# A change to a kernel

A Trainium2 kernel in raw Bass. Each change is traced through the code before it is run; then its result is given, and at the end why.

## The inputs

From the reference program:

~~~python
kernel_name = 'mk_seq_preln_d1_jaxref_r4_13ca23'
~~~

The reference program's inputs, by name, type and shape:

~~~text
L0_attn_x: float32 [8, 512, 256]
L0_attn_wq: float32 [256, 256]
L0_attn_wk: float32 [256, 256]
L0_attn_wv: float32 [256, 256]
L0_attn_wo: float32 [256, 256]
L0_attn_wg1: float32 [256, 128]
L0_attn_wg2: float32 [128, 256]
L0_attn_norm_w: float32 [256]
L0_ffn_centroids: float32 [8, 256]
L0_ffn_ln_g: float32 [8, 256]
L0_ffn_ln_b: float32 [8, 256]
L0_ffn_w1: float32 [8, 1024, 256]
L0_ffn_b1: float32 [8, 1024]
L0_ffn_w2: float32 [8, 256, 1024]
L0_ffn_b2: float32 [8, 256]
~~~

## The kernel

This version passes the check below. Parts that the changes do not touch are left out, as marked.

~~~python
from contextlib import ExitStack
from collections import namedtuple
import numpy as np
import concourse.bass as bass
from concourse import mybir
ALU = mybir.AluOpType
ACT = mybir.ActivationFunctionType
F32 = mybir.dt.float32
BF16 = mybir.dt.bfloat16
F32R = mybir.dt.float32r
I32 = mybir.dt.int32
U8 = mybir.dt.uint8
AX_X = mybir.AxisListType.X
P = 128
EPS = 1e-5
Step = namedtuple("Step", "half par of")
def before(s, n):
    v = s.par - n
    return Step(s.half + v // s.of, v % s.of, s.of)
def number(s):
    return s.half * s.of + s.par
def need(eng, sem, per, s, k):
    base = per * s.par + k + 1
    if not isinstance(s.half, int):
        eng.wait_ge(sem, s.half * (s.of * per) + base)
    elif s.of * per * s.half + base > 1:
        eng.wait_ge(sem, s.of * per * s.half + base)
def start_at_one(eng, sems):
    for s in sems:
        eng.sem_inc(s, 1)
def build_program(nc, x, wq, wk, wv, wo, wg1, wg2, norm_w, centroids_t, ln_g, ln_b, w1_t, b1, w2_t, b2, out):
    NSEQ, T, D = x.shape
    G1 = wg1.shape[1]
    E = b2.shape[0]
    F = w1_t.shape[1] // (E * (D // P))
    TJ = T // P
    DC = D // P
    H = D // P
    NCH = H * TJ
    FC = F // P
# ... lines 41 to 47 left out
    RW = 2 * D + 1
    SKIP = 2 * N
    SLOTS = 4
    PAIRS = NCH // 2
# ... lines 52 to 64 stand in the diff
        arena = sb("arena", [P, ARENA], F32)
        class Layout:
            def __init__(self, at, end):
                self.at, self.end = at, end
            def take(self, n):
                self.at += n
                assert self.at <= self.end, (self.at, self.end)
                return arena[:, self.at - n:self.at]
            def take_rounded(self, name, n):
                self.take(n)
                return nc.alloc_sbuf_tensor_at(name, [P, n], F32R, offset=arena_at + 4 * (self.at - n))[:, :]
        lay = Layout(0, PHASE1_AB)
        x_sb = [lay.take(TJ * D) for _ in range(2)]
# ... lines 78 to 82 left out
        kq = [lay.take(2 * H * T) for _ in range(2)]
        decay = [lay.take(2 * H * T) for _ in range(2)]
        v_sb = [lay.take(TJ * D) for _ in range(2)]
        gate = [lay.take(TJ * D) for _ in range(2)]
        attn_t = [lay.take(NCH * P) for _ in range(2)]
# ... lines 88 to 94 left out
        lay = Layout(PHASE1_AB, ARENA)
        o_sb = lay.take(TJ * D)
        o_t = lay.take(DC * T)
        x_res = lay.take(TJ * D)
        x1 = lay.take(TJ * D)
        xn2 = lay.take(TJ * D)
        xn2_t = lay.take(DC * T)
# ... lines 102 to 117 stand in the diff
        is_max = lay2.take(WIDE)
        first = lay2.take(NT)
        onehot = lay2.take(WIDE)
        count_e = lay2.take(WIDE)
# ... lines 122 to 139 left out
        k_mix = [sb(f"k_mix{i}", [P, PAIRS * P], F32)[:, :] for i in range(2)]
        b2_sb = Layout(max(lay2.at, lay3.at), ARENA).take(E * D)
        ident = sb("ident", [P, P], F32)
        ones = sb("ones", [P, P], F32)
        masks = sb("masks", [P, LEVELS * NCH * HALF], U8)
        y_out = [k_mix[i // 2][:, i % 2 * D:(i % 2 + 1) * D] for i in range(SLOTS)]
# ... lines 146 to 149 left out
        norm_col = sb("norm_col", [P, DC], F32)
        cent_sb = sb("cent_sb", [P, DC * E], F32)
        g_col = sb("g_col", [P, E * DC], F32)
        b_col = sb("b_col", [P, E * DC], F32)
        b1_col = sb("b1_col", [P, E * FC], F32)
        aff = sb("aff", [P, NT * E], F32)
        iota_e = sb("iota_e", [P, E], F32)
        iota_t = sb("iota_t", [P, TS], F32)
        iota_p = sb("iota_p", [P, 1], F32)
        minus_half = sb("minus_half", [P, TJ], F32)
        tile_expert = sb("tile_expert", [P, TS], I32)
        take_idx = sb("take_idx", [P, TS], I32)
        put_idx = sb("put_idx", [P, TS], I32)
        take_now = sb("take_now", [P, SLOTS], I32)
        put_now = sb("put_now", [P, SLOTS], I32)
        aff_best = sb("aff_best", [P, TJ], F32)
        stat = {n: sb(f"{n}_stat", [P, TJ, 6], F32) for n in "xouz"}
        mom = {n: sb(f"{n}_mom", [P, TJ, 2], F32) for n in "xouz"}
        var_eps = {n: sb(f"{n}_vareps", [P, TJ], F32) for n in "xouz"}
        rstd = {n: sb(f"{n}_rstd", [P, TJ], F32) for n in "xouz"}
        shift = {n: sb(f"{n}_shift", [P, TJ], F32) for n in "xouz"}
        bank_a = [ctx.enter_context(nc.psum_tensor(f"bank_a{i}", [P, 512], F32)) for i in range(2)]
        bank_l = [ctx.enter_context(nc.psum_tensor(f"bank_l{i}", [P, 512], F32)) for i in range(2)]
        bank_b = [ctx.enter_context(nc.psum_tensor(f"bank_b{i}", [P, 512], F32)) for i in range(2)]
        bank_c = [ctx.enter_context(nc.psum_tensor(f"bank_c{i}", [P, 512], F32)) for i in range(2)]
        s_x = [sem(f"x_loaded{i}") for i in range(2)]
        s_xres = sem("xres_loaded")
        s_row_out = sem("rows_stored")
        s_wqk = sem("wqk_loaded")
# ... lines 179 to 186 stand in the diff
        s_held = sem("wait_held")
        s_wo = sem("wo_scaled")
        s_stat = {n: sem(f"{n}_stats") for n in "xouz"}
        s_mom = {n: sem(f"{n}_moments") for n in "xouz"}
        s_ve = {n: sem(f"{n}_var_eps") for n in "xouz"}
        s_rstd = {n: sem(f"{n}_rstd_ready") for n in "xouz"}
        s_shift = {n: sem(f"{n}_shift_ready") for n in "xouz"}
        s_xn = sem("xn_ready")
        s_tp = sem("xn_transposed")
        s_xnt = sem("xnt_ready")
        s_kz = sem("kz_done")
        s_k = sem("k_ready")
        s_f = sem("f_ready")
        s_f0 = sem("decay0_ready")
        s_qz = sem("qz_done")
        s_qs = sem("q_sigmoid_ready")
        s_q = sem("q_ready")
        s_g1z = sem("g1z_done")
        s_g1 = sem("g1_ready")
        s_vz = sem("vz_done")
        s_v = sem("v_ready")
        s_gz = sem("gatez_done")
        s_gate = sem("gate_ready")
        s_qk = sem("qk_ready")
        s_tree = sem("decay_tree")
        s_q0 = sem("q0_ready")
        s_dz = sem("diag_summed")
        s_at0 = sem("attn_diag_set")
        s_lev = sem("level_scores")
        s_up = sem("level_update")
        s_mix = sem("keys_mixed")
        s_pick = sem("level_picked")
        s_k7 = sem("k_transposed")
        s_kt = sem("k_tok_ready")
# ... lines 221 to 224 left out
        s_on = sem("on_ready")
        s_ot = sem("on_transposed")
        s_ont = sem("ont_ready")
        s_y = sem("proj_done")
        s_x1 = sem("x1_ready")
        s_xn2 = sem("xn2_ready")
        s_t2 = sem("xn2_transposed")
        s_xn2t = sem("xn2t_ready")
        s_affz = sem("aff_done")
        s_best = sem("best_ready")
        s_aff = sem("aff_ready")
        s_alpha = sem("alpha_ready")
        s_base = sem("base_ready")
        s_zn = sem("zn_ready")
# ... lines 239 to 243 left out
        s_idx = sem("indices_ready")
        s_take = sem("take_idx_ready")
        s_rows = [sem(f"rows_gathered{i}") for i in range(SLOTS)]
        s_zt = sem("z_transposed")
# ... lines 248 to 256 stand in the diff
        s_yb = sem("y_biased")
        s_yo = sem("y_ready")
        s_put = sem("put_idx_ready")
        s_out = [sem(f"rows_out{i}") for i in range(SLOTS)]
# ... lines 261 to 270 left out
        def strided(base, at, *dims):
            return bass.AP(base.tensor, base.offset + at, [list(base.ap[0]), *[list(d) for d in dims]])
# ... lines 273 to 298 left out
        def split_chunks(ap):
            return ap.rearrange("p (m two s) -> p m two s", two=2, s=P)
        x_t = x.rearrange("b (j p) d -> b p j d", p=P)
        rows_t = rows.rearrange("(b j p) r -> b p j r", p=P, j=TJ)
        def seq_rows(ap, s):
            if isinstance(s.half, int):
                return ap[number(s)]
            return ap[bass.ds(number(s), 1)].squeeze(0)
        def need_apart(eng, sem, per, s, k):
            need(eng, sem, per, s, k)
            eng.sem_inc(s_held, 1)
        def column(buf, t):
            if isinstance(t.half, int):
                return buf[:, number(t):number(t) + 1]
            return buf[:, bass.ds(number(t), 1)]
        def aff_of(c):
            if isinstance(c.half, int):
                return aff[:, number(c) * TJ * E:(number(c) + 1) * TJ * E]
            return aff[:, bass.ds(number(c) * (TJ * E), TJ * E)]
        def expert_of(t):
            if isinstance(t.half, int):
                return tile_expert[0:1, number(t):number(t) + 1]
# ... lines 321 to 333 stand in the diff
                a = Step(i // 2, i % 2, 2)
                step(a if i < NSEQ else None, before(a, 1) if 0 < i <= NSEQ else None, before(a, 2) if i > 1 else None,
                     before(a, -1) if i + 1 < NSEQ else None)
            for i in range(2):
                at(i)
            with eng.Fori(1, NSEQ // 2 - 1) as half:
                for par in range(2):
                    a = Step(half, par, 2)
                    step(a, before(a, 1), before(a, 2), before(a, -1))
            for i in range(NSEQ - 2, NSEQ + 2):
                at(i)
        def rounds(eng, turn):
            for i in range(SLOTS):
                turn(Step(0, i, SLOTS))
            with eng.Fori(1, LAST - 1) as r:
                for i in range(SLOTS):
                    turn(Step(r, i, SLOTS))
            for i in range((LAST - 1) * SLOTS, TILES):
                turn(Step(i // SLOTS, i % SLOTS, SLOTS))
        def exists(t):
# ... lines 354 to 359 stand in the diff
            sp.dma_start(wq_sb.rearrange("p (c n) -> p c n", c=DC), wq.rearrange("(c p) n -> p c n", p=P)).then_inc(s_wqk, 16)
            sp.dma_start(tiles(x_sb[1]), x_t[1]).then_inc(s_x[1], 16)
            sp.dma_start(wo_sb.rearrange("p (c n) -> p c n", c=DC), wo.rearrange("(c p) n -> p c n", p=P)).then_inc(s_wo_in, 16)
            sp.dma_start(norm_col[:, :], norm_w).then_inc(s_wo_in, 16)
            sp.dma_start(cent_sb[:, :], centroids_t).then_inc(s_small, 16)
# ... lines 365 to 372 stand in the diff
                    sp.dma_start(tiles(x_sb[nxt.par]), seq_rows(x_t, nxt)).then_inc(s_x[nxt.par], 16)
                if b is not None:
                    need_apart(sp, s_x1, 2, b, 0)
                    sp.dma_start(tiles(x_res), seq_rows(x_t, b)).then_inc(s_xres, 16)
                if c is not None:
                    need_apart(sp, s_zn, TJ, c, TJ)
                    need_apart(sp, s_base, 1, c, 1)
                    need_apart(sp, s_alpha, 1, c, 1)
                    sp.dma_start(seq_rows(rows_t, c), tiles(row_sb, RW)).then_inc(s_row_out, 16)
# ... lines 382 to 397 stand in the diff
                made += 1
                ins.then_inc(s_setup, 1)
                pool.wait_ge(s_setup, made)
            own(pool.memset(ident[:, :], 0.0))
# ... lines 402 to 425 left out
            def norm(n, s):
                need_apart(pool, s_mom[n], TJ, s, TJ)
                pool.tensor_scalar(var_eps[n][:, :], mom[n][:, :, 1], EPS, None, ALU.add).then_inc(s_ve[n], 1)
                need(pool, s_ve[n], 1, s, 1)
                pool.tensor_tensor(rstd[n][:, :], var_eps[n][:, :], minus_half[:, :], ALU.pow).then_inc(s_rstd[n], 1)
            def step(a, b, c, nxt):
                if c is not None:
                    need(pool, s_on, TJ, c, 0)
                    norm("o", c)
                if a is not None:
                    dec = decay[a.par]
                    need(pool, s_f0, H, a, H)
                    need(pool, s_state, 5, before(a, 2), 5)
                    for l in range(1, LEVELS + 1):
                        if l > 1:
                            need(pool, s_tree, LEVELS, a, l - 1)
                        two = tree(dec, l - 1).rearrange("p (n two) -> p n two", two=2)
                        pool.tensor_tensor(tree(dec, l), two[:, :, 0], two[:, :, 1], ALU.mult).then_inc(s_tree, 1)
# ... lines 444 to 446 left out
                if a is not None:
# ... lines 448 to 450 left out
                    pool.tensor_tensor(split_chunks(qk), split_chunks(q_raw), keys(kq[a.par]), ALU.mult).then_inc(s_qk, 1)
                    need(pool, s_o, 2, before(a, 2), 2)
                    pool.tensor_tensor(queries(kq[a.par]), q_raw.rearrange("p (m s) -> p m s", s=2 * P),
                                       tree(dec, 0).rearrange("p (m s) -> p m s", s=2 * P), ALU.mult).then_inc(s_q0, 1)
                if nxt is not None:
                    need(pool, s_xn, TJ, nxt, 0)
                    norm("x", nxt)
                if c is not None:
                    need(pool, s_zn, TJ, c, 0)
                    norm("z", c)
                    need(pool, s_xn2, TJ, c, TJ)
                    pool.wait_ge(s_row_out, number(c) * 16 + 16)
                    pool.tensor_tensor(tiles(row_sb, RW)[:, :, D:2 * D], tiles(x1), tiles(xn2), ALU.add).then_inc(s_base, 1)
            norm("x", Step(0, 0, 2))
            make_masks()
            pipeline(pool, step)
            pool.wait_ge(s_aff, NSEQ + 1)
# ... lines 468 to 477 left out
            pool.wait_ge(s_idx, 3)
            def gather(t):
                p = t.par
                need(pool, s_yo, 1, before(t, SLOTS), 1)
                pool.tensor_copy(take_now[:, p:p + 1], column(take_idx, t)).then_inc(s_take, 1)
                need_apart(pool, s_take, 1, t, 1)
                pool.indirect_dma_start(out=gathered[p], out_offset=None, in_=rows,
                                        in_offset=bass.IndirectOffsetOnAxis(ap=take_now[:, p:p + 1], axis=0)).then_inc(s_rows[p], 16)
            def scatter(t):
                p = t.par
                if not isinstance(t.half, int) or t.half > 0:
                    pool.wait_ge(s_out[p], t.half * 16)
                pool.tensor_copy(put_now[:, p:p + 1], column(put_idx, t)).then_inc(s_put, 1)
                need_apart(pool, s_put, 1, t, 1)
                need_apart(pool, s_yo, 1, t, 1)
                pool.indirect_dma_start(out=out, out_offset=bass.IndirectOffsetOnAxis(ap=put_now[:, p:p + 1], axis=0),
# ... lines 494 to 503 stand in the diff
            rounds(pool, turn)
            for p in range(SLOTS):
# ... lines 506 to 512 stand in the diff
            def copy(dst, src):
                return act.activation(dst, src, ACT.Copy)
            def mix(b, l, h):
                need(act, s_lev, H * LEVELS, b, H * (l - 1) + h + 1 if l > 0 else 0)
                if l == 0:
                    need(act, s_k, H, b, h + 1)
                for odd in range(2):
                    if l > 0:
                        need(act, s_up, 2 * H * LEVELS, b, 2 * (H * (l - 1) + h) + odd + 1)
                    copy(mixed_to(k_mix[l % 2], h, l, odd), mixed_from(kq[b.par], h, l, odd)).then_inc(s_mix, 1)
            def normed(n, dst, src, s, j, done):
                act.activation(dst, tiles(src)[:, j], ACT.Identity, bias=shift[n][:, j:j + 1],
                               scale=rstd[n][:, j:j + 1]).then_inc(done, 1)
            def x_norm(a):
                need(act, s_shift["x"], 1, a, 1)
                need(act, s_tp, DC, a, 0)
                for j in range(TJ):
                    normed("x", tiles(xn)[:, j], x_sb[a.par], a, j, s_xn)
            def xn_copy(a, i):
# ... lines 532 to 534 left out
                copy(xn_t[:, i * T:(i + 1) * T], bank_a[i][:, :]).then_inc(s_xnt, 1)
            def k_sigmoid(a, h):
                need(act, s_kz, H, a, h + 1)
                if h == 0:
                    need(act, s_k7, 1, before(a, 2), 1)
                act.activation(keys(kq[a.par], h), split_chunks(bank_a[h][:, :]), ACT.Sigmoid).then_inc(s_k, 1)
            def one_minus_k(a, h):
                if h == 0:
                    need(act, s_up, 2 * H * LEVELS, before(a, 2), 2 * H * LEVELS)
                need(act, s_k, H, a, h + 1)
                act.activation(split_chunks(tree(decay[a.par], 0)[:, h * T:(h + 1) * T]), keys(kq[a.par], h), ACT.Copy,
                               bias=1.0, scale=-1.0).then_inc(s_f, 1)
            def q_sigmoid(a, h):
                need(act, s_qz, H, a, h + 1)
                if h == 0:
                    need(act, s_qk, 1, a, 0)
                    need(act, s_q0, 1, a, 0)
                act.activation(q_raw[:, h * T:(h + 1) * T], bank_a[h][:, :], ACT.Sigmoid).then_inc(s_qs, 1)
# ... lines 553 to 555 left out
            def o_copy(c, i):
# ... lines 557 to 559 left out
                copy(o_t[:, i * T:(i + 1) * T], bank_c[i][:, :]).then_inc(s_ont, 1)
            def g1_copy(a):
                need(act, s_g1z, 1, a, 1)
                copy(g1_t, bank_a[0][:, :]).then_inc(s_g1, 1)
            def k_tok_copies(b):
                need(act, s_k7, 1, b, 1)
                need(act, s_kv, 2, b, 0)
                copy(k_tok[:, 0:512], bank_b[0][:, :]).then_inc(s_kt, 1)
                copy(k_tok[:, 512:768], bank_b[1][:, 0:256]).then_inc(s_kt, 1)
            def xn2_norm(c):
                need(act, s_shift["u"], 1, c, 1)
                need(act, s_base, 1, c, 0)
                need(act, s_stat["z"], TJ, c, 0)
                need(act, s_t2, DC, c, 0)
                for j in range(TJ):
                    normed("u", tiles(xn2)[:, j], x1, c, j, s_xn2)
            def xn2_copies(c):
                need(act, s_affz, 1, c, 0)
                for i in range(DC):
                    need(act, s_t2, DC, c, i + 1)
                    copy(xn2_t[:, i * T:(i + 1) * T], bank_c[i][:, :]).then_inc(s_xn2t, 1)
            def v_copy(a, i):
                if i == 0:
                    need(act, s_o, 2, before(a, 2), 2)
                need(act, s_vz, 2, a, i + 1)
                copy(v_sb[a.par][:, i * 512:(i + 1) * 512], bank_a[1 - i][:, :]).then_inc(s_v, 1)
            def gate_sigmoid(a, i):
                if i == 0:
                    need(act, s_og, 2, before(a, 2), 2)
                need(act, s_gz, 2, a, i + 1)
                act.activation(gate[a.par][:, i * 512:(i + 1) * 512], bank_a[1 - i][:, :], ACT.Sigmoid).then_inc(s_gate, 1)
            def affinities(c):
                need(act, s_affz, 1, c, 1)
                need(act, s_best, 1, c, 1)
                copy(aff_of(c), bank_c[0][:, 0:TJ * E]).then_inc(s_aff, 1)
                act.activation(tiles(row_sb, RW)[:, :, 2 * D], aff_best[:, :], ACT.Sigmoid).then_inc(s_alpha, 1)
            def zn_norm(c):
                need(act, s_shift["z"], 1, c, 1)
                act.wait_ge(s_row_out, number(c) * 16 + 16)
                for j in range(TJ):
                    normed("z", tiles(row_sb, RW)[:, j, 0:D], xn2, c, j, s_zn)
            def step(a, b, c, nxt):
# ... lines 602 to 610 stand in the diff
                of(b, mix, 2, 1)
                of(c, o_norm, 0)
                of(c, o_norm, 1)
                of(b, mix, 3, 0)
# ... lines 615 to 625 left out
                for l in (5, 6):
                    for h in range(H):
                        of(b, mix, l, h)
                of(a, q_sigmoid, 1)
# ... lines 630 to 645 stand in the diff
            act.wait_ge(s_idx, 3)
            def gains(t):
                e = act.value_load(expert_of(t), min_val=0, max_val=E - 1)
                need(act, s_zt, 1, t, 1)
                need(act, s_h, 2, before(t, 2), 2)
# ... lines 651 to 667 stand in the diff
                    need(act, s_hb, 2, t, i + 1)
                    w = slice(i * F // 2, (i + 1) * F // 2)
# ... lines 670 to 698 stand in the diff
            start_at_one(pe, [s_tp, s_kz, s_qz, s_g1z, s_vz, s_gz, s_dz, s_lev, s_k7, s_kv, s_o, s_ot, s_y, s_t2, s_affz, s_zt, s_h, s_ye])
            def level(b, l, h):
                buf = kq[b.par]
                if l == 0:
                    need(pe, s_q0, 1, b, 1)
                need(pe, s_mix, 2 * H * LEVELS, b, 2 * (H * l + h + 1))
                need(pe, s_pick, 2 * LEVELS, b, 2 * max(l - 1, 0))
                for m in range(h * PAIRS // H, (h + 1) * PAIRS // H):
                    bank = bank_l[l % 2][:, m * P:(m + 1) * P].rearrange("p (two n h) -> p two n h", two=2, h=2 ** l)
                    ins = pe.matmul(bank, k_mix[l % 2][:, m * P:(m + 1) * P], level_queries(buf, m, l), start=True, stop=True)
                ins.then_inc(s_lev, 1)
            def transposes(a, i):
                need(pe, s_xn, TJ, a, TJ)
                need(pe, s_at0, H, a, 0)
                for j in range(TJ):
                    m = pe.transpose(bank_a[i][:, j * P:(j + 1) * P], tiles(xn)[:, j, i * P:(i + 1) * P], ident[:, :])
# ... lines 715 to 718 left out
            def k_proj(a, h, i):
                need(pe, s_xnt, DC, a, max(h, i) + 1)
                m = channels(wk_sb, D, h, bank_a[h], i)
                if i == DC - 1:
                    m.then_inc(s_kz, 1)
            def q_proj(a, h, i):
                need(pe, s_k, H, a, h + 1)
                m = channels(wq_sb, D, h, bank_a[h], i)
                if i == DC - 1:
                    m.then_inc(s_qz, 1)
            def g1_proj(a, i):
                need(pe, s_q, H, a, 1)
                m = channels(wg1_sb, G1, 0, bank_a[0], i)
                if i == DC - 1:
                    m.then_inc(s_g1z, 1)
            def v_proj(a, half):
                if half == 0:
                    need(pe, s_q, H, a, 2)
                else:
                    need(pe, s_g1, 1, a, 1)
                for j in range(2):
                    for i in range(DC):
                        t0 = i * T + (2 * half + j) * P
# ... lines 742 to 744 left out
            def gate_proj(a, half):
                need(pe, s_g1, 1, a, 1)
                need(pe, s_v, 2, a, half + 1)
                for j in range(2):
                    t0 = (2 * half + j) * P
                    m = pe.matmul(bank_a[1 - half][:, j * D:(j + 1) * D], g1_t[:, t0:t0 + P], wg2_sb[:, :], start=True, stop=True)
                m.then_inc(s_gz, 1)
            def diagonal(a, h):
                need(pe, s_qk, 1, a, 1)
                need(pe, s_gate, 2, a, h + 1)
                pe.matmul(bank_a[1 - h][:, :], ones[:, :], qk[:, h * T:(h + 1) * T], start=True, stop=True).then_inc(s_dz, 1)
# ... lines 756 to 776 left out
            def outputs(b, half, between=None):
                need(pe, s_pick, 2 * LEVELS, b, 2 * LEVELS)
                need(pe, s_state, 5, b, 5)
                for c in (2 * half, 2 * half + 1):
                    for h in range(H):
                        dst = bank_b[half][:, c % 2 * D + h * P:c % 2 * D + (h + 1) * P]
                        t0 = h * T + c * P
# ... lines 784 to 803 left out
            def out_proj(c, half, j):
                need(pe, s_ont, DC, c, DC)
                for i in range(DC):
                    t0 = i * T + (2 * half + j) * P
# ... lines 808 to 891 left out
            pe.matmul(bank_a[0][:, 0:WIDE], not_below, onehot, start=True, stop=True)
            pe.matmul(bank_a[1][:, 0:WIDE], ones[:, :], onehot, start=True, stop=True).then_inc(s_rank, 1)
# ... lines 894 to 900 left out
            def z_transposes(t):
                p = t.par
                pe.wait_ge(s_rows[p], t.half * 16 + 16)
                need(pe, s_xl, DC, t, 0)
                for i in range(DC):
                    m = pe.transpose(bank_b[0][:, i * P:(i + 1) * P], gathered[p][:, i * P:(i + 1) * P], ident[:, :])
# ... lines 907 to 936 stand in the diff
            pe.wait_ge(s_w2, 16 * E)
            def turn(t):
                if exists(before(t, -1)):
                    up(before(t, -1))
                if exists(before(t, -2)):
                    z_transposes(before(t, -2))
                down(t)
            rounds(pe, turn)
# ... lines 945 to 951 stand in the diff
            def moments(n, s):
                for j in range(TJ):
                    need_apart(dve, s_stat[n], TJ, s, j + 1)
                    dve.bn_aggr(mom[n][:, j, :], stat[n][:, j, :]).then_inc(s_mom[n], 1)
            def stats(n, src, s):
                sums(n, src, range(TJ))
                moments(n, s)
            def shifts(n, s):
                need(dve, s_rstd[n], 1, s, 1)
                dve.scalar_tensor_tensor(out=shift[n][:, :], in0=mom[n][:, :, 0], scalar=-1.0, in1=rstd[n][:, :],
                                         op0=ALU.mult, op1=ALU.mult).then_inc(s_shift[n], 1)
            def x_stats(a):
                dve.wait_ge(s_x[a.par], a.half * 16 + 16)
                stats("x", x_sb[a.par], a)
            def update(b, l, h):
                need(dve, s_lev, H * LEVELS, b, H * l + h + 1)
                if l > 0:
                    need(dve, s_tree, LEVELS, b, l)
                    need(dve, s_up, 2 * H * LEVELS, b, 2 * (H * (l - 1) + h + 1))
                for second in range(2):
                    half = updated(kq[b.par], h, l, second)
                    dve.tensor_tensor(half, half, factor(decay[b.par], h, l, second), ALU.mult).then_inc(s_up, 1)
            def pick(b, l):
                if l == 0:
                    need_apart(dve, s_at0, H, b, H)
                else:
                    need_apart(dve, s_pick, 2 * LEVELS, b, 2 * l)
                for odd in range(2):
                    m0 = (2 * l + odd) * PAIRS * HALF
                    mask = masks[:, m0:m0 + PAIRS * HALF].rearrange("p (m n h) -> p m n h", m=PAIRS, h=2 ** l)
                    scores = bank_l[l % 2][:, :].rearrange("p (m two s) -> p m two s", m=PAIRS, two=2)[:, :, odd, :]
                    dve.copy_predicated(picked(attn_t[b.par], l, odd), mask, scores.rearrange("p m (n h) -> p m n h", h=2 ** l)).then_inc(s_pick, 1)
            def attn_diagonal(a, h):
                need(dve, s_o, 2, before(a, 2), 2)
                need(dve, s_dz, H, a, h + 1)
                dve.tensor_tensor(attn_t[a.par][:, h * T:(h + 1) * T].rearrange("p (n t) -> p n t", t=P),
                                  bank_a[1 - h][:, :].rearrange("p (n t) -> p n t", t=P),
                                  ident[:, :].unsqueeze(1).broadcast_to([P, TJ, P]), ALU.mult).then_inc(s_at0, 1)
            def largest(c):
                need(dve, s_affz, 1, c, 1)
                need(dve, s_alpha, 1, c, 0)
                dve.tensor_reduce(aff_best[:, :], bank_c[0][:, 0:TJ * E].rearrange("p (j e) -> p j e", e=E), AX_X,
                                  ALU.max).then_inc(s_best, 1)
            def decays(a, h):
                need(dve, s_f, H, a, h + 1)
                f = tree(decay[a.par], 0)[:, h * T:(h + 1) * T]
                dve.scalar_tensor_tensor(out=f, in0=f, scalar=0.5, in1=f, op0=ALU.is_equal,
                                         op1=ALU.subtract).then_inc(s_f0, 1)
            def q_mult(a, h):
                need(dve, s_qs, H, a, h + 1)
                dve.tensor_tensor(q_raw[:, h * T:(h + 1) * T], bank_a[h][:, :], q_raw[:, h * T:(h + 1) * T],
                                  ALU.mult).then_inc(s_q, 1)
            def residual(c, half):
                need(dve, s_y, 2, c, half + 1)
                if half == 0:
                    dve.wait_ge(s_xres, number(c) * 16 + 16)
                    need(dve, s_base, 1, c, 0)
                w = slice(half * 512, half * 512 + 512)
                dve.tensor_tensor(x1[:, w], bank_c[half][:, :], x_res[:, w], ALU.add).then_inc(s_x1, 1)
            def states(b):
                need(dve, s_kv, 2, b, 1)
                f7 = tree(decay[b.par], LEVELS)
# ... lines 1014 to 1025 left out
            def gating(b, i):
                if i == 0:
                    need(dve, s_gate, 2, b, 2)
                    need(dve, s_ot, DC, b, 0)
                need(dve, s_o, 2, b, i + 1)
                w = slice(i * 512, i * 512 + 512)
                dve.scalar_tensor_tensor(out=o_sb[:, w], in0=bank_b[i][:, :], scalar=QSCALE, in1=gate[b.par][:, w],
                                         op0=ALU.mult, op1=ALU.mult).then_inc(s_og, 1)
            def step(a, b, c, nxt):
# ... lines 1035 to 1037 left out
                def output(b, largest_of=None, diagonal_of=None):
                    of(diagonal_of, attn_diagonal, 0)
                    of(b, gating, 0)
                    if b is not None:
                        need(dve, s_og, 2, b, 1)
                        sums("o", o_sb, (0, 1))
# ... lines 1044 to 1049 stand in the diff
                        of(b, pick, l - 1)
                    of(b, update, l, 1)
                level(0)
                if c is not None:
                    need(dve, s_og, 2, c, 2)
                    sums("o", o_sb, (2, 3))
                    moments("o", c)
                level(1)
                if c is not None:
                    need(dve, s_on, TJ, c, 0)
# ... lines 1060 to 1065 stand in the diff
                level(5)
                of(a, decays, 1)
                level(6)
                of(b, pick, 6)
                if c is not None:
                    for half in range(2):
                        residual(c, half)
                        if a is None:
                            need(dve, s_x1, 2, c, half + 1)
                            sums("u", x1, (2 * half, 2 * half + 1))
                of(a, q_mult, 1)
                if c is not None:
                    if a is not None:
                        need(dve, s_x1, 2, c, 2)
                        sums("u", x1, range(TJ))
                    moments("u", c)
                if a is None:
                    of(b, states)
                    if c is not None:
                        need(dve, s_xn2, TJ, c, 0)
                        shifts("u", c)
                    of(b, output)
                    if c is not None:
                        need(dve, s_xn2, TJ, c, TJ)
                        stats("z", xn2, c)
                        need(dve, s_zn, TJ, c, 0)
                        shifts("z", c)
                        largest(c)
                    return
# ... lines 1095 to 1101 stand in the diff
                    stats("z", xn2, c)
                if nxt is not None:
                    need(dve, s_xn, TJ, nxt, 0)
                    shifts("x", nxt)
                if c is not None:
                    need(dve, s_zn, TJ, c, 0)
# ... lines 1108 to 1117 stand in the diff
            for i in range(DC):
                dve.tensor_scalar(wo_sb[:, i * D:(i + 1) * D], wo_sb[:, i * D:(i + 1) * D], norm_col[:, i:i + 1], None,
                                  ALU.mult).then_inc(s_wo, 1)
# ... lines 1121 to 1133 left out
            dve.wait_ge(s_aff, NSEQ + 1)
            dve.wait_ge(s_zn, TJ * NSEQ + 1)
            dve.wait_ge(s_base, NSEQ + 1)
# ... lines 1137 to 1145 left out
            own(dve.tensor_copy(count_e.rearrange("p (e t) -> p t e", e=E), te(bank_a[1][:, 0:WIDE])))
# ... lines 1147 to 1154 left out
            own(dve.tensor_tensor(n_e, upto, prior, ALU.subtract))
# ... lines 1156 to 1184 left out
            dve.tensor_copy(tile_expert[:, :], texp_f).then_inc(s_idx, 1)
# ... lines 1186 to 1190 left out
            dve.tensor_copy(take_idx[:, :], slot_f[:, 3 * TS:4 * TS]).then_inc(s_idx, 1)
            dve.tensor_tensor(put_idx[:, :], slot_f[:, 0:TS], slot_f[:, 3 * TS:4 * TS], ALU.add).then_inc(s_idx, 1)
            dve.wait_ge(s_idx, 3)
            dve.wait_ge(s_b2, 16)
            def bias_h(t, n):
                e = dve.value_load(expert_of(t), min_val=0, max_val=E - 1)
                need(dve, s_hl, 2, t, 0)
                need(dve, s_h, 2, t, n + 1)
                b = b1_col[:, bass.ds(e * FC + n * FC // 2, FC // 2)]
                dve.tensor_tensor(h_sb[:, n * 512:(n + 1) * 512].rearrange("p (k t) -> p k t", t=P),
                                  bank_a[n][:, :].rearrange("p (k t) -> p k t", t=P),
                                  b.unsqueeze(2).broadcast_to([P, FC // 2, P]), ALU.add).then_inc(s_hb, 1)
            def low_h(t):
                for n in range(2):
                    need(dve, s_hr, 2, t, n + 1)
                    w = slice(n * F // 2, (n + 1) * F // 2)
                    dve.scalar_tensor_tensor(out=h_low[:, w], in0=h_sb[:, w], scalar=0.0, in1=h_high[:, w],
                                             op0=ALU.max, op1=ALU.subtract).then_inc(s_hl, 1)
            def finish(t):
                p = t.par
                e = dve.value_load(expert_of(t), min_val=0, max_val=E - 1)
                need(dve, s_ye, 1, t, 1)
                need(dve, s_yo, 1, t, 0)
                dve.tensor_tensor(y_sb, bank_c[p % 2][:, 0:D], b2_sb[:, bass.ds(e * D, D)], ALU.add).then_inc(s_yb, 1)
                need(dve, s_yb, 1, t, 1)
                if not isinstance(t.half, int) or t.half > 0:
                    dve.wait_ge(s_out[p], t.half * 16)
                dve.scalar_tensor_tensor(out=y_out[p], in0=y_sb, scalar=gathered[p][:, 2 * D:2 * D + 1],
                                         in1=gathered[p][:, D:2 * D], op0=ALU.mult, op1=ALU.add).then_inc(s_yo, 1)
            def turn(t):
                one = before(t, -1) if exists(before(t, -1)) else None
                low_h(t)
                if one is not None:
                    bias_h(one, 0)
                if not isinstance(t.half, int) or number(t) > 0:
# ... lines 1226 to 1235 stand in the diff
    import concourse.bacc as bacc
    from concourse.bass_utils import run_bass_kernel_spmd
    def columns(a):
        n, d = a.shape
# ... lines 1240 to 1244 left out
    E, F, D = g["ffn_w1"].shape
    arrays = {
# ... lines 1247 to 1250 left out
        "w1": g["ffn_w1"].reshape(E, F, D // P, P).transpose(3, 0, 2, 1).reshape(P, -1),
        "b1": columns(g["ffn_b1"]),
        "w2": g["ffn_w2"].reshape(E, D, F // P, P).transpose(3, 0, 2, 1).reshape(P, -1),
# ... lines 1254 to 1257 left out
    args = [nc.dram_tensor(k, v.shape, mybir.dt.from_np(v.dtype), kind="ExternalInput").ap() for k, v in arrays.items()]
    shape = g["attn_x"].shape
    out = nc.dram_tensor("out", (shape[0] * shape[1], shape[2]), F32, kind="ExternalOutput").ap()
# ... lines 1261 to 1263 left out
~~~

## The check

Each version is built for the chip and then run in the instruction-level simulator with its race detector on. The run must end, and the outputs must be finite and agree with the reference within bounds. A version can fail by a data race, a semaphore race, a deadlock, NaN or inf, wrong values, a read of memory that it has not written, or a refusal by the build. The simulator fills memory that was never written with NaN and refuses most reads of bytes that still belong to an earlier tile. The race detector takes semaphore waits and drains, with what follows from them, as order. Queue order serves between TensorE's matmuls and transposes, except in the row-tile case below; on another engine it does not order a compute instruction's write after an earlier compute instruction's read, whatever the distance. It also counts as data races, when nothing orders them, two engines on one PSUM bank and 32-partition quadrant, reads included; two matmuls from different row tiles of one tiling mode into one bank and quadrant; and two Pool instructions in which different Q7 cores both read or both write the same 16 partitions, the cores being counted from each operand's start partition. A wait on an engine's compute instruction covers its earlier compute instructions. Most reads of SBUF or PSUM bytes last written under another tensor's name are refused, padding included.

## Change 1, to the kernel above

~~~diff
--- before.py
+++ after.py
@@ -52,13 +52,14 @@
     LAST = (TILES - 1) // SLOTS
     assert D == 2 * P and T == 4 * P and G1 == P and NSEQ % 2 == 0 and E == 8
     rows = nc.dram_tensor("routed_rows", (N, RW), F32, kind="Internal").ap()
+    low_rows = nc.dram_tensor("w2_low_parts", (P, E * FC * D), F32, kind="Internal").ap()
     ctx = ExitStack()
     with ctx:
         def sb(name, shape, dt):
             return ctx.enter_context(nc.sbuf_tensor(name, shape, dt))
         def sem(name):
             return ctx.enter_context(nc.semaphore(name))
-        w1_sb = sb("w1_sb", [P, E * DC * F], F32)
+        w2_high = sb("w2_high", [P, E * FC * D], F32R)
         PHASE1_AB = 24576
         ARENA = 33808
         arena_at = nc.sbuf_base
@@ -102,16 +103,23 @@
         row_sb = lay.take(TJ * RW + 4)[:, 0:TJ * RW]
         wo_sb = lay.take(DC * D)
         mask_f = xn2[:, 0:LEVELS * 2 * HALF]
+        PART = 1024
+        PARTS = E * FC * D // PART
+        lay0 = Layout(PHASE1_AB, ARENA)
+        part_low = [lay0.take_rounded("part_low0", PART)]
+        part_raw = [lay0.take(PART)]
+        lay0.take(TJ * D)
+        part_raw.append(lay0.take(PART))
+        lay0.take(TJ * D)
+        part_low.append(lay0.take_rounded("part_low1", PART))
         lay3 = Layout(0, PHASE1_AB)
-        w2_sb = lay3.take(E * FC * D)
-        w2_high = [lay3.take_rounded(f"w2_high{i}", FC * D) for i in range(2)]
-        w2_low = [lay3.take_rounded(f"w2_low{i}", FC * D) for i in range(2)]
+        w2_low = lay3.take_rounded("w2_low", E * FC * D)
+        w1_now = [lay3.take(DC * F) for _ in range(SLOTS)]
         lay3 = Layout(PHASE1_AB, ARENA)
         gathered = [lay3.take(RW + 3)[:, 0:RW] for _ in range(SLOTS)]
         h_sb = lay3.take(F)
         h_high = lay3.take_rounded("h_high", F)
         h_low = lay3.take_rounded("h_low", F)
-        w1_now = lay3.take(DC * F)
         lay2 = Layout(PHASE1_AB, ARENA)
         WIDE = NT * E
         aff_max = lay2.take(NT)
@@ -179,8 +187,12 @@
         s_wvg = sem("wvg_loaded")
         s_wo_in = sem("wo_loaded")
         s_small = sem("small_loaded")
-        s_w1 = sem("w1_loaded")
-        s_w2 = sem("w2_loaded")
+        s_w1 = [sem(f"w1_loaded{i}") for i in range(SLOTS)]
+        s_raw = [sem(f"w2_part_loaded{i}") for i in range(2)]
+        s_high = sem("w2_part_high_ready")
+        s_low = sem("w2_part_low_ready")
+        s_low_out = [sem(f"w2_part_low_stored{i}") for i in range(2)]
+        s_w2 = sem("w2_low_loaded")
         s_b2 = sem("b2_loaded")
         s_const = sem("constants_ready")
         s_setup = sem("setup_step")
@@ -248,9 +260,6 @@
         s_xl = sem("xl_ready")
         s_h = sem("h_done")
         s_hb = sem("h_biased")
-        s_now = sem("w1_now_ready")
-        s_wh = sem("w2_high_ready")
-        s_wl = [sem(f"w2_low{i}_ready") for i in range(2)]
         s_hl = sem("h_low_ready")
         s_hr = sem("h_high_ready")
         s_ye = sem("y_done")
@@ -321,13 +330,6 @@
             return tile_expert[0:1, bass.ds(number(t), 1)]
         def ones_wide():
             return ones[:, 0:1].broadcast_to([P, WIDE])
-        def low_w2(eng, t, n):
-            e = eng.value_load(expert_of(t), min_val=0, max_val=E - 1)
-            need(eng, s_ye, 1, before(t, 2), 1)
-            need(eng, s_wh, 2, t, n + 1)
-            w = FC * D // 2
-            eng.tensor_tensor(w2_low[t.par % 2][:, n * w:(n + 1) * w], w2_sb[:, bass.ds(e * (FC * D) + n * w, w)],
-                              w2_high[t.par % 2][:, n * w:(n + 1) * w], ALU.subtract).then_inc(s_wl[n], 1)
         block = ctx.enter_context(nc.Block())
         def pipeline(eng, step):
             def at(i):
@@ -354,6 +356,9 @@
             return not isinstance(t.half, int) or number(t) < TILES
         @block.sync
         def _(sp):
+            def store_low(n):
+                sp.wait_ge(s_low, n + 1)
+                sp.dma_start(low_rows[:, n * PART:(n + 1) * PART], part_low[n % 2].bitcast(F32)).then_inc(s_low_out[n % 2], 16)
             sp.sem_inc(s_row_out, 16)
             sp.dma_start(tiles(x_sb[0]), x_t[0]).then_inc(s_x[0], 16)
             sp.dma_start(wk_sb.rearrange("p (c n) -> p c n", c=DC), wk.rearrange("(c p) n -> p c n", p=P)).then_inc(s_wqk, 16)
@@ -365,8 +370,13 @@
             sp.dma_start(g_col[:, :], ln_g).then_inc(s_small, 16)
             sp.dma_start(b_col[:, :], ln_b).then_inc(s_small, 16)
             sp.dma_start(b1_col[:, :], b1).then_inc(s_small, 16)
-            for e in range(E):
-                sp.dma_start(w1_sb[:, e * DC * F:(e + 1) * DC * F], w1_t[:, e * DC * F:(e + 1) * DC * F]).then_inc(s_w1, 16)
+            for n in range(PARTS):
+                if n > 1:
+                    sp.wait_ge(s_low, n - 1)
+                sp.dma_start(part_raw[n % 2], w2_t[:, n * PART:(n + 1) * PART]).then_inc(s_raw[n % 2], 16)
+                if n > 0:
+                    store_low(n - 1)
+            store_low(PARTS - 1)
             def step(a, b, c, nxt):
                 if nxt is not None and b is not None:
                     need_apart(sp, s_xn, TJ, b, TJ)
@@ -382,16 +392,25 @@
                 if a is None and b is not None:
                     need(sp, s_o, 2, b, 2)
                     need(sp, s_og, 2, b, 2)
+                    for i in range(2):
+                        sp.wait_ge(s_low_out[i], 16 * (PARTS // 2))
                     for e in range(E):
                         w = slice(e * FC * D, (e + 1) * FC * D)
-                        sp.dma_start(w2_sb[:, w], w2_t[:, w]).then_inc(s_w2, 16)
+                        sp.dma_start(w2_low[:, w].bitcast(F32), low_rows[:, w]).then_inc(s_w2, 16)
             pipeline(sp, step)
             need(sp, s_y, 2, Step(NSEQ // 2 - 1, 1, 2), 2)
             sp.wait_ge(s_row_out, 16 * NSEQ + 16)
             sp.dma_start(b2_sb, b2.rearrange("e f -> (e f)").partition_broadcast(P)).then_inc(s_b2, 16)
+            def turn(t):
+                p = t.par
+                e = sp.value_load(expert_of(t), min_val=0, max_val=E - 1)
+                need(sp, s_h, 2, before(t, SLOTS), 2)
+                sp.dma_start(w1_now[p], w1_t[:, bass.ds(e * (DC * F), DC * F)]).then_inc(s_w1[p], 16)
+            sp.wait_ge(s_idx, 3)
+            rounds(sp, turn)
         @block.gpsimd
         def _(pool):
-            start_at_one(pool, [*s_ve.values(), *s_rstd.values(), s_tree, s_qk, s_q0, s_base, s_take, s_put, s_wl[1]])
+            start_at_one(pool, [*s_ve.values(), *s_rstd.values(), s_tree, s_qk, s_q0, s_base, s_take, s_put])
             made = 0
             def own(ins):
                 nonlocal made
@@ -494,10 +513,7 @@
                                         in_=y_out[p], in_offset=None, bounds_check=N - 1, oob_is_err=False).then_inc(s_out[p], 16)
             for p in range(SLOTS):
                 gather(Step(0, p, SLOTS))
-            low_w2(pool, Step(0, 0, SLOTS), 1)
             def turn(t):
-                if exists(before(t, -1)):
-                    low_w2(pool, before(t, -1), 1)
                 if exists(before(t, -SLOTS)):
                     gather(before(t, -SLOTS))
                 scatter(t)
@@ -506,7 +522,7 @@
                 pool.wait_ge(s_out[p], 16 * ((TILES - p + SLOTS - 1) // SLOTS))
         @block.scalar
         def _(act):
-            start_at_one(act, [s_mix, s_xn, s_f, s_on, s_xnt, s_k, s_qs, s_g1, s_v, s_gate, s_kt, s_ont, s_xn2, s_xn2t, s_aff, s_alpha, s_zn, s_xl, s_now, s_wh, s_hr])
+            start_at_one(act, [s_mix, s_xn, s_f, s_on, s_xnt, s_k, s_qs, s_g1, s_v, s_gate, s_kt, s_ont, s_xn2, s_xn2t, s_aff, s_alpha, s_zn, s_xl, s_hr])
             act.dma_start(wg1_sb.rearrange("p (c n) -> p c n", c=DC), wg1.rearrange("(c p) n -> p c n", p=P)).then_inc(s_wvg, 16)
             act.dma_start(wv_sb.rearrange("p (c n) -> p c n", c=DC), wv.rearrange("(c p) n -> p c n", p=P)).then_inc(s_wvg, 16)
             act.dma_start(wg2_sb, wg2).then_inc(s_wvg, 16)
@@ -602,9 +618,14 @@
                 def of(s, f, *args):
                     if s is not None:
                         f(s, *args)
+                def parts(i, j):
+                    if b is None:
+                        for n in range(i, j):
+                            high(n)
                 of(a, xn_copy, 0)
                 of(b, mix, 1, 0)
                 of(a, xn_copy, 1)
+                parts(0, 6)
                 of(b, mix, 1, 1)
                 of(a, k_sigmoid, 0)
                 of(b, mix, 2, 0)
@@ -630,16 +651,21 @@
                 of(b, k_tok_copies)
                 of(a, g1_copy)
                 of(a, v_copy, 0)
+                parts(6, 10)
                 of(c, xn2_norm)
                 of(a, v_copy, 1)
                 of(a, gate_sigmoid, 0)
                 of(c, xn2_copies)
                 of(a, gate_sigmoid, 1)
                 of(nxt, x_norm)
+                parts(10, PARTS)
                 of(a, mix, 0, 0)
                 of(a, mix, 0, 1)
                 of(c, zn_norm)
                 of(c, affinities)
+            def high(n):
+                act.wait_ge(s_raw[n % 2], 16 * (n // 2) + 16)
+                copy(w2_high[:, n * PART:(n + 1) * PART], part_raw[n % 2]).then_inc(s_high, 1)
             x_norm(Step(0, 0, 2))
             pipeline(act, step)
             act.wait_ge(s_small, 64)
@@ -651,17 +677,6 @@
                 for i in range(DC):
                     act.activation(xl_t[t.par % 2][:, i * P:(i + 1) * P], bank_b[0][:, i * P:(i + 1) * P], ACT.Identity,
                                    bias=b_col[:, bass.ds(e * DC + i, 1)], scale=g_col[:, bass.ds(e * DC + i, 1)]).then_inc(s_xl, 1)
-            def copy_w1(t, n):
-                e = act.value_load(expert_of(t), min_val=0, max_val=E - 1)
-                need(act, s_h, 2, before(t, 1), n + 1)
-                w = slice(n * F // 2, (n + 1) * F // 2)
-                src = w1_sb[:, bass.ds(e * (DC * F), DC * F)].rearrange("p (c f) -> p c f", c=DC)
-                copy(w1_now.rearrange("p (c f) -> p c f", c=DC)[:, :, w], src[:, :, w]).then_inc(s_now, 1)
-            def high_w2(t, n):
-                e = act.value_load(expert_of(t), min_val=0, max_val=E - 1)
-                need(act, s_ye, 1, before(t, 2), 1)
-                w = FC * D // 2
-                copy(w2_high[t.par % 2][:, n * w:(n + 1) * w], w2_sb[:, bass.ds(e * (FC * D) + n * w, w)]).then_inc(s_wh, 1)
             def relu(t):
                 need(act, s_ye, 1, t, 0)
                 for i in range(2):
@@ -670,29 +685,11 @@
                     act.activation(h_high[:, w], h_sb[:, w], ACT.Relu).then_inc(s_hr, 1)
             def turn(t):
                 relu(t)
-                one = before(t, -1) if exists(before(t, -1)) else None
-                two = before(t, -2) if exists(before(t, -2)) else None
-                if one is not None:
-                    high_w2(one, 0)
-                if two is not None:
-                    copy_w1(two, 0)
-                if one is not None:
-                    high_w2(one, 1)
-                if two is not None:
-                    gains(two)
-                    copy_w1(two, 1)
-            act.wait_ge(s_w1, 16 * E)
-            act.wait_ge(s_w2, 16 * E)
+                if exists(before(t, -2)):
+                    gains(before(t, -2))
             act.wait_ge(s_row_out, 16 * NSEQ + 16)
-            t0, t1 = Step(0, 0, SLOTS), Step(0, 1, SLOTS)
-            for n in range(2):
-                copy_w1(t0, n)
-            gains(t0)
-            gains(t1)
-            for n in range(2):
-                high_w2(t0, n)
-            for n in range(2):
-                copy_w1(t1, n)
+            gains(Step(0, 0, SLOTS))
+            gains(Step(0, 1, SLOTS))
             rounds(act, turn)
         @block.tensor
         def _(pe):
@@ -907,30 +904,28 @@
                 m.then_inc(s_zt, 1)
             def up(t):
                 need(pe, s_xl, DC, t, DC)
+                pe.wait_ge(s_w1[t.par], t.half * 16 + 16)
                 for k in range(FC):
                     if k % 4 == 0:
                         need(pe, s_hb, 2, before(t, 1), k // 4 + 1)
-                        need(pe, s_now, 2, t, k // 4 + 1)
                     for i in range(DC):
-                        m = pe.matmul(bank_a[k // 4][:, k % 4 * P:(k % 4 + 1) * P], w1_now[:, i * F + k * P:i * F + (k + 1) * P],
+                        m = pe.matmul(bank_a[k // 4][:, k % 4 * P:(k % 4 + 1) * P], w1_now[t.par][:, i * F + k * P:i * F + (k + 1) * P],
                                       xl_t[t.par % 2][:, i * P:(i + 1) * P], start=(i == 0), stop=(i == DC - 1))
                     if k % 4 == 3:
                         m.then_inc(s_h, 1)
             def down(t):
                 p = t.par % 2
+                e = pe.value_load(expert_of(t), min_val=0, max_val=E - 1)
                 need(pe, s_yb, 1, before(t, 2), 1)
                 for k in range(FC):
                     if k % 4 == 0:
                         need(pe, s_hr, 2, t, k // 4 + 1)
                         need(pe, s_hl, 2, t, k // 4 + 1)
-                        need(pe, s_wh, 2, t, k // 4 + 1)
-                        need(pe, s_wl[k // 4], 1, t, 1)
                     for n, (h, w) in enumerate(((h_low, w2_high), (h_high, w2_low), (h_high, w2_high))):
-                        m = pe.matmul(bank_c[p][:, 0:D], h[:, k * P:(k + 1) * P], w[p][:, k * D:(k + 1) * D],
+                        m = pe.matmul(bank_c[p][:, 0:D], h[:, k * P:(k + 1) * P], w[:, bass.ds(e * (FC * D) + k * D, D)],
                                       start=(k == 0 and n == 0), stop=(k == FC - 1 and n == 2))
                 m.then_inc(s_ye, 1)
             pe.wait_ge(s_idx, 3)
-            pe.wait_ge(s_w1, 16 * E)
             z_transposes(Step(0, 0, SLOTS))
             z_transposes(Step(0, 1, SLOTS))
             up(Step(0, 0, SLOTS))
@@ -945,7 +940,7 @@
         @block.vector
         def _(dve):
             start_at_one(dve, [*s_stat.values(), *s_mom.values(), *s_shift.values(), s_f0, s_q, s_up, s_pick, s_state, s_og,
-                               s_x1, s_at0, s_best, s_hb, s_wl[0], s_hl, s_yb, s_yo])
+                               s_x1, s_at0, s_best, s_hb, s_hl, s_yb, s_yo])
             def sums(n, src, js):
                 for j in js:
                     dve.bn_stats(stat[n][:, j, :], tiles(src)[:, j]).then_inc(s_stat[n], 1)
@@ -1044,6 +1039,10 @@
                     of(largest_of, largest)
                     of(diagonal_of, attn_diagonal, 1)
                     of(b, gating, 1)
+                def parts(i, j):
+                    if b is None:
+                        for n in range(i, j):
+                            low(n)
                 def level(l):
                     of(b, update, l, 0)
                     if l > 0:
@@ -1060,6 +1059,7 @@
                     shifts("o", c)
                 level(2)
                 level(3)
+                parts(0, 6)
                 of(a, decays, 0)
                 level(4)
                 of(a, q_mult, 0)
@@ -1095,7 +1095,9 @@
                 if c is not None:
                     need(dve, s_xn2, TJ, c, 0)
                     shifts("u", c)
+                parts(6, 10)
                 of(nxt, x_stats)
+                parts(10, PARTS)
                 of(b, states)
                 if c is not None:
                     need(dve, s_xn2, TJ, c, TJ)
@@ -1108,10 +1110,18 @@
                     shifts("z", c)
                 output(b, c, a)
                 if b is None:
+                    for i in range(2):
+                        dve.wait_ge(s_low_out[i], 16 * (PARTS // 2))
                     dve.wait_ge(s_mask, 1)
                     dve.tensor_copy(masks[:, :].rearrange("p (l m s) -> p l m s", m=PAIRS, s=HALF),
                                     mask_f.rearrange("p (l s) -> p l s", s=HALF).unsqueeze(2).broadcast_to([P, 2 * LEVELS, PAIRS, HALF])).then_inc(s_mask, 1)
                     dve.wait_ge(s_mask, 2)
+            def low(n):
+                dve.wait_ge(s_high, n + 1)
+                if n > 1:
+                    dve.wait_ge(s_low_out[n % 2], 16 * (n // 2))
+                w = slice(n * PART, (n + 1) * PART)
+                dve.tensor_tensor(part_low[n % 2], part_raw[n % 2], w2_high[:, w], ALU.subtract).then_inc(s_low, 1)
             x_stats(Step(0, 0, 2))
             shifts("x", Step(0, 0, 2))
             dve.wait_ge(s_wo_in, 32)
@@ -1226,10 +1236,8 @@
                     finish(before(t, 1))
                 if one is not None:
                     bias_h(one, 1)
-                    low_w2(dve, one, 0)
             for n in range(2):
                 bias_h(Step(0, 0, SLOTS), n)
-            low_w2(dve, Step(0, 0, SLOTS), 0)
             rounds(dve, turn)
             finish(Step(LAST, (TILES - 1) % SLOTS, SLOTS))
 def kernel(**inputs):
~~~

### Trace

1. The diff, hunk by hunk.
- Allocation: DRAM `low_rows` is added, and `w1_sb` gives way to `w2_high` (F32R).
- Arena: `lay0` places `part_low`/`part_raw`. `lay3` now holds one whole `w2_low` and four `w1_now` slots.
- Semaphores: `s_w1` becomes four. `s_raw[2]`, `s_high`, `s_low` and `s_low_out[2]` are new. `s_now`, `s_wh` and `s_wl` go, with `low_w2`.
- Sync: part loads and `store_low`, `w2_low` loads from `low_rows`, and a per-tile `w1_now` load.
- Pool: the `low_w2` calls go.
- Scalar: `parts` calls `high(n)` at three places in `step`; `copy_w1` and `high_w2` go.
- Tensor: `up` waits on `s_w1[t.par]`; `down` indexes the whole `w2_high`/`w2_low` by expert.
- Vector: `parts` calls `low(n)` at three places in `step`; a wait on `s_low_out` precedes the masks.

2. Sizes. `bias_h` uses 512 columns per half, so F = 1024 and FC = 8; also D = 256, DC = 2, E = 8. `E*FC*D` = 16384, so PARTS = 16. `w2_high` takes 65536 bytes per partition, and the removed `w1_sb` (8*2*1024 floats) took the same. `lay3`: 16384 + 4*2048 = 24576, exactly PHASE1_AB, and the assert is `<=`. `lay0` takes six blocks of 1024 out of 9232. Space closes.

3. Where do the part buffers lie? In `lay` order, `part_low0` is `o_sb`, `part_raw[0]` is `o_t`, `x_res` is skipped, `part_raw[1]` is `x1`, `xn2` is skipped (it holds `mask_f`), and `part_low1` is `xn2_t`. During step i = 0, b and c are None, so the printed users of those four blocks are idle.

4. Operands. The store and load use `.bitcast(F32)` against F32 DRAM, so no DMA casts; the Trainium skill's DMA page says that casts need the GpSimd queue and that a float32r destination always casts. Whether the builder accepts an F32R matmul operand whose bytes came through an F32 view is not shown. Names match: `low` writes `part_low0/1` and the store reads them under those names; the load writes `w2_low` and `down` reads it there.

5. The sync queue at the start. n = 0 loads raw 0; n = 1 loads raw 1, then `store_low(0)` waits `s_low` ≥ 1; n = 2 waits `s_low` ≥ 1, loads raw 2, then `store_low(1)` waits 2; n = 15 waits 14. `low(n)` follows `s_high` ≥ n+1, so `s_low` ≥ n-1 means that both readers of the raw slot are done. `low(2)` waits `s_low_out[0]` ≥ 16, the store of part 0. The part ring is sound in itself, provided that Scalar and Vector reach their calls in a compatible order.

6. First group, i = 0: a = Step(0,0,2), b = c = None, nxt = Step(0,1,2). Scalar runs `xn_copy` 0 and 1, then `parts(0, 6)`, before `k_sigmoid`. Vector runs `parts(0, 6)` after `level(3)`, where b = None makes the level work empty, and before `decays(a, 0)`. Scalar's six copies depend only on raw loads, which need `s_low` from Vector, and Vector is there without needing anything later from Scalar. `s_high` reaches 6 and `s_low` 6. Closes.

7. Second group. Scalar calls `parts(6, 10)` after `v_copy(a, 0)`. That needs `v_proj`, which needs `s_q`, from Vector's `q_mult`. Vector runs `q_mult(a, 1)` before its own `parts(6, 10)`. So Scalar reaches `high(6)`; `s_high` and `s_low` reach 10. Closes.

8. Third group: do both engines place it alike around the norm of the next sequence? Scalar:
`of(a, gate_sigmoid, 1)`
`of(nxt, x_norm)`
`parts(10, PARTS)`
Vector:
`parts(6, 10)`
`of(nxt, x_stats)`
`parts(10, PARTS)`
`of(b, states)`
and only later `need(dve, s_xn, TJ, nxt, 0)` and `shifts("x", nxt)`.
They are not alike: Scalar has the norm first, Vector has the parts before the shift that the norm needs.

9. Values. `x_norm(nxt)` begins with `need(act, s_shift["x"], 1, a, 1)`. With par = 1, per = 1, k = 1, base = 1*1 + 1 + 1 = 3, half = 0, so Scalar waits for `s_shift["x"]` ≥ 3. `start_at_one` gives 1, and `shifts("x", Step(0, 0, 2))` before the pipeline gives 2. The third increment is `shifts("x", nxt)`, after Vector's `parts(10, PARTS)`.

Vector's `low(10)` begins with `dve.wait_ge(s_high, n + 1)`, that is 11. `s_high` is not in Scalar's `start_at_one` list and is raised only in `high`; after part 9 it stands at 10. `high(10)` follows `x_norm(nxt)` in Scalar's stream. So Scalar at 2 of 3 waits for Vector, and Vector at 10 of 11 waits for Scalar.

10. Could something break the cycle? nxt is not None at i = 0, because `i + 1 < NSEQ` holds for any even NSEQ. The lines between Vector's `parts(10, PARTS)` and `shifts("x", nxt)` are printed, and the `shifts("x", ...)` call lies after. A wait holds its engine's stream, so neither engine can skip ahead. Sync cannot help: it loads raw 10 once `s_low` ≥ 9 and raw 11 once `s_low` ≥ 10, then stops at `store_low(10)`, which needs `s_low` ≥ 11. Pool's `norm("x", nxt)` supplies only `s_rstd`, which `shifts` itself awaits. The cycle stands on every schedule.

11. Last trip, i = NSEQ + 1: b is None again there, since b exists only for `0 < i <= NSEQ`. Scalar's `parts` would recopy all 16 parts from `o_t` and `x1` into `w2_high`. Vector's `parts(0, 6)` comes before its `if a is None` return, so `low(0)` would write `part_low0` over `o_sb`, with no printed wait on Scalar's `o_norm` of the last sequence. That is a race and ruined weights, but it lies behind the deadlock.

12. Routed phase. Sync waits `s_idx` ≥ 3 before loading `w1_now`, and Vector raises that after `s_aff`, `s_zn` and `s_base` have closed phase 1. `need(sp, s_h, 2, before(t, SLOTS), 2)` gives thresholds 2p + 3 - 8 ≤ 1 for the first four tiles, so no wait; for tile 4 it asks 3, meaning both halves of tile 0. `up` waits `t.half * 16 + 16` on a semaphore per slot. Closes. `down` reads `w2_low` after `pe.wait_ge(s_w2, 16 * E)`. Closes.

13. Weighing. The cycle in steps 8 to 10 is met in the first pipeline step and is certain. The repeat in step 11 is real but later. The F32R point in step 4 is the only thing that could act earlier, at the build, and nothing printed supports it. The forecast is that Scalar and Vector wait on each other for ever at i = 0.

Verdict before the run: it deadlocks (chance of passing: 2 in 100).

### Result

The version deadlocked.

~~~text
DeadlockException: Deadlock detected!
simulate(): machine quiescent with 20 timeline(s) still parked — deadlock:
  Core 0: ACT waits for DVE, DVE waits for ACT.
  The program has branches, so an instruction said to be still to come may never run.
  Core 0: ACT is stuck at I-1387 (EventSemaphore, just before kernel.py:540): x_shift_ready (Sem140) is 2 and must be >= 3. DVE I-6634 (TensorScalarPtr, 
~~~

## Trying a fix

Steps 8 to 10 found this cycle: Scalar holds `x_shift_ready` at 2, needing 3, while Vector's `low(10)` needs `s_high` at 11. Scalar's third group must precede `x_norm`. The replay of step 11 also needs a guard that excludes the last trip on both engines.

~~~diff
--- before.py
+++ after.py
@@ -620,5 +620,5 @@
                         f(s, *args)
                 def parts(i, j):
-                    if b is None:
+                    if b is None and c is None:
                         for n in range(i, j):
                             high(n)
@@ -658,6 +658,6 @@
                 of(c, xn2_copies)
                 of(a, gate_sigmoid, 1)
+                parts(10, PARTS)
                 of(nxt, x_norm)
-                parts(10, PARTS)
                 of(a, mix, 0, 0)
                 of(a, mix, 0, 1)
@@ -1041,5 +1041,5 @@
                     of(b, gating, 1)
                 def parts(i, j):
-                    if b is None:
+                    if b is None and c is None:
                         for n in range(i, j):
                             low(n)
~~~

Scalar now raises `s_high` to 16 before it asks for the third shift, so Vector can finish its parts and supply that shift. The printed `gate_proj` waits need nothing later from Vector. With `c` tested too, only i = 0 runs the parts, giving 16 increments of `s_high` and `s_low`. Left-out tensor ordering and the F32R view of `w2_low` remain risks, but the printed counts and space close, so a pass is likely. Chance of passing: 84 in 100.

The patched version passed the check.

The run confirms the patched version as a whole (it was not run on a chip); neither the reorder nor the two guards was tested alone. By the printed lines it removes both faults, and it keeps all of the change except that Scalar's norm of the next sequence no longer precedes parts 10 to 15. "must precede `x_norm`" is too strong: by the printed lines, moving Vector's `parts(10, PARTS)` after `shifts("x", nxt)` would also break the cycle (not run).

## Why change 1 failed

The rule comes from the code: a wait holds its engine's instruction stream, so two streams have to meet their mutual handoffs in one compatible order. Before the change Scalar and Vector had no part handoff in this step that could close a cycle with the norm's.

The second rule is that a guard has to be true only on the trips meant. `b is None` holds while the pipeline fills and again while it drains.

A chip would hang too (not run): the Trainium skill's hang page lists an unsatisfiable set of semaphore waits as a cause of hangs.

The trace in hindsight. The forecast before the first run was right, and steps 8 to 10 decided it. Step 4's doubt about F32R bytes written through an F32 view is settled for this kernel's `w2_low`, loaded from `low_rows`, as far as the build and the check go, since the patched version passed.

Step 11's second fault, the rerun at i = NSEQ + 1, was never reached in the failing run. The patched version does not have it: both `parts` helpers test `b is None and c is None`, which holds only at i = 0. Its consequence, a race on `o_sb` and overwritten weights, rests on printed lines, and no run showed it.

To carry over. When work split between two engines is interleaved into an existing step, compare on both engines where each group stands relative to every other handoff between them, with the semaphore counts of the first trip. Check too on which trips the guard is true, the draining ones included.
